# A change to a kernel

A Trainium2 kernel in raw Bass. Each change is traced through the code before it is run; then its result is given, and at the end why.

## The inputs

The reference program's inputs, by name, type and shape:

~~~text
L0_attn_a_x: float32 [4, 1024, 128]
L0_attn_a_Wq: float32 [128, 128]
L0_attn_a_Wk: float32 [128, 128]
L0_attn_a_Wv: float32 [128, 128]
L0_attn_a_Wo: float32 [128, 128]
L0_attn_b_Wq: float32 [128, 128]
L0_attn_b_bq: float32 [128]
L0_attn_b_Wk: float32 [128, 128]
L0_attn_b_bk: float32 [128]
L0_attn_b_Wv: float32 [128, 128]
L0_attn_b_bv: float32 [128]
L0_attn_b_Wa: float32 [16, 128]
L0_attn_b_ba: float32 [16]
L0_attn_b_Wb: float32 [16, 128]
L0_attn_b_bb: float32 [16]
L0_attn_b_conv_q: float32 [128, 1, 4]
L0_attn_b_conv_k: float32 [128, 1, 4]
L0_attn_b_conv_v: float32 [128, 1, 4]
L0_attn_b_Wo: float32 [128, 128]
L0_attn_b_bo: float32 [128]
L0_ffn_gate_w: float32 [128, 8]
L0_ffn_w1: float32 [8, 128, 256]
L0_ffn_w2: float32 [8, 256, 128]
L0_ffn_w3: float32 [8, 128, 256]
~~~

## The kernel

This version passes the check below. Parts that the changes do not touch are left out, as marked.

~~~python
from contextlib import ExitStack
import concourse.bass as bass
from concourse import mybir
F32 = mybir.dt.float32
BF16 = mybir.dt.bfloat16
ALU = mybir.AluOpType
ACT = mybir.ActivationFunctionType
AX = mybir.AxisListType
P = 128
H = 16
D = P // H
B = 4
S = 1024
N = B * S
NT = N // P
TB = S // P
CH = 512
# ... lines 18 to 21 left out
NPART = 3
# ... lines 23 to 26 left out
GH = 4
NQ = H // GH
E, F = 8, 256
# ... lines 30 to 32 left out
    def __init__(self, eng, sem, start=0):
        self.eng, self.sem, self.n = eng, sem, start
    def done(self, ins):
        ins.then_inc(self.sem, 1)
        self.n = self.n + 1
        self.eng.wait_ge(self.sem, self.n)
def wait_used(eng, sem, value):
    if not (isinstance(value, int) and value <= 0):
        eng.wait_ge(sem, value)
def repeat(eng, n, body):
    body(0)
    with eng.Fori(1, n) as i:
        body(i)
# ... lines 46 to 50 left out
class Mem:
    def __init__(self, nc, ctx, phase):
        self.nc, self.ctx, self.phase, self.used = nc, ctx, phase, []
    def sb(self, name, shape, dt=F32):
        return self.ctx.enter_context(self.nc.sbuf_tensor(f"{self.phase}_{name}", shape, dt))
    def ps(self, name, shape, dt=F32):
        return self.ctx.enter_context(self.nc.psum_tensor(f"{self.phase}_{name}", shape, dt))
    def sem(self, name):
        s = self.ctx.enter_context(self.nc.semaphore(f"{self.phase}_{name}"))
        self.used.append(s)
        return s
    def sems(self, name, n):
        return [self.sem(f"{name}{i}") for i in range(n)]
# ... lines 64 to 78 left out
def load_and_turn_weights(nc, g, ins):
    with ExitStack() as ctx:
# ... lines 81 to 96 left out
        s_chain = m.sem("chain")
# ... lines 98 to 120 left out
        def _(pool):
# ... lines 122 to 127 left out
            pool.affine_select(out=g.ident[:, :], in_=g.ident[:, :], compare_op=ALU.not_equal, fill=1.0,
                               base=0, pattern=[[-1, P]], channel_multiplier=1).then_inc(s_id, 1)
            for d in range(D):
                for i, w in enumerate([D / (D - 1), 1.0 / (D - 1)]):
                    v = g.varsel[:, i, 32 * i:32 * i + H]
                    pool.wait_ge(s_sel, 2 * d + i)
                    pool.affine_select(out=v, in_=v, compare_op=ALU.not_equal, fill=w, base=-H * d,
                                       pattern=[[-1, H]], channel_multiplier=1).then_inc(s_sel, 1)
# ... lines 136 to 176 left out
        s_chain = m.sem("chain")
# ... lines 178 to 202 left out
def project_qkv(nc, g, scr):
    with ExitStack() as ctx:
# ... lines 205 to 216 left out
        s_xn = m.sems("xn", 2)
# ... lines 218 to 258 left out
            def body(i, last):
                for p in range(2):
                    if not (last and p == 1):
                        normalise(i + p, 1 - p)
                    wait_used(act, s_out[p], 16 * NDMA * i)
                    for w in range(2):
                        act.wait_ge(s_proj[w][p], i + 1)
                        wait_used(act, s_var[p], i)
                        act.activation(square[w][:, p, :], ps_qk[w][p][:, :], ACT.Square).then_inc(s_sq[w][p], 1)
                        act.activation(parts[w][:, p, 0, :], ps_qk[w][p][:, :], ACT.Copy).then_inc(s_p1[w][p], 1)
                    for w in range(2):
                        act.wait_ge(s_r[w][p], i + 1)
                        act.activation(parts[w][:, p, 1, :], rest[w][:, p, :], ACT.Copy).then_inc(s_p2[w][p], 1)
                    act.wait_ge(s_var[p], i + 1)
                    act.activation(vparts[:, p, 0, :], ps_var[0:48, :], ACT.Copy).then_inc(s_v1[p], 1)
                    act.wait_ge(s_vr[p], i + 1)
                    act.activation(vparts[:, p, 1, :], vrest[:, p, :], ACT.Copy).then_inc(s_v2[p], 1)
# ... lines 276 to 285 left out
            def body(i, last):
                for p in range(2):
                    pe.wait_ge(s_xnT[p], i + 1)
                    for w in range(2):
                        wait_used(pe, s_r[w][p], i)
                        pe.matmul(ps_qk[w][p][:, :], g.wT[:, w, :], xnT[:, p, :], start=True,
                                  stop=True).then_inc(s_proj[w][p], 1)
                    wait_used(pe, s_vout[1 - p], i + p)
                    for t in range(CT):
                        mm = pe.matmul(ps_v[:, t * P:(t + 1) * P], xnT[:, p, t * P:(t + 1) * P], g.wT[:, 2, :],
                                       start=True, stop=True)
                    mm.then_inc(s_v[p], 1)
                    if not (last and p == 1):
                        turn(i + p, 1 - p)
                    wait_used(pe, s_vr[1 - p], i + p)
                    for w in range(2):
                        pe.wait_ge(s_sq[w][p], i + 1)
                        mm = pe.matmul(ps_var[0:48, :], g.varsel[:, w, :], square[w][:, p, :],
                                       start=(w == 0), stop=(w == 1))
                    mm.then_inc(s_var[p], 1)
# ... lines 306 to 339 left out
        def _(sp):
            def store(c):
                i, p = c // 2, c % 2
                tok = slice(c * CH, (c + 1) * CH)
# ... lines 344 to 364 left out
def load_terms(sp, g, scr, b, s, i):
    heads, tok, row = slice(s * GH, (s + 1) * GH), slice(b * S, (b + 1) * S), i * NPART * K1
# ... lines 367 to 376 left out
STRIP = 32
def attend(nc, g, scr):
    with ExitStack() as ctx:
# ... lines 380 to 456 left out
            def body(b, first, last):
                for s in range(NQ):
                    if not (last and s == NQ - 1):
                        max_rows(NQ * b + s + 1, (s + 1) % NQ)
                    if not last:
                        sp.wait_ge(s_prob, 2 * STEPS * (NQ * b + s + 1))
                        load(b + 1, s)
# ... lines 464 to 466 left out
        def _(pe):
            def scores_for_max(b, s, a, k):
# ... lines 469 to 475 left out
                for c in range(P // STRIP):
                    at = qt * P + c * STRIP
# ... lines 478 to 482 left out
            def scores_for_prob(b, s, j):
# ... lines 484 to 489 left out
                for c in range(P // STRIP):
                    at = kt * P + c * STRIP
# ... lines 492 to 532 left out
            def body(b, first, last):
                for s in range(NQ):
                    for i in range(STEPS):
                        a = i + LEAD
                        k, a = (1, a) if a < STEPS else (2, a - STEPS)
                        for half in range(2):
                            if not (last and s + k >= NQ):
                                scores_for_max(*nxt(b, s, k), a, half)
                            scores_for_prob(b, s, 2 * i + half)
                        w = i - PV_LAG
                        if w >= 0:
                            pv(b, s, w // 2, w % 2)
                        elif not (first and s == 0):
                            pv(*prev(b, s), (w + STEPS) // 2, w % 2)
                        if i == PV_LAG + 1 and not (first and s == 0):
                            combine(*prev(b, s), 1)
                        if i == STEPS // 2 + PV_LAG + 1:
                            combine(b, s, 0)
                        if i == STEPS - LEAD + 1 and not (last and s == NQ - 1):
                            turn_max(*nxt(b, s, 1))
# ... lines 553 to 557 left out
        def _(act):
# ... lines 559 to 568 left out
            def take_max(u):
# ... lines 570 to 572 left out
                act.activation(nm_rows[:, :], ps_acc[0][0:STEPS, 0:P], ACT.Copy).then_inc(s_split, 1)
            take_max(0)
            def body(b, first, last):
                for s in range(NQ):
                    u = NQ * b + s
                    for j in range(2 * STEPS):
                        if j == 2 * (STEPS - LEAD + 3) and not (last and s == NQ - 1):
                            take_max(u + 1)
                        if j in (COPY_AT, COPY_AT + 2) and not (first and s == 0):
                            copy_acc(*prev(b, s), 1, (j - COPY_AT) // 2)
                        if j in (STEPS + COPY_AT, STEPS + COPY_AT + 2):
                            copy_acc(b, s, 0, (j - STEPS - COPY_AT) // 2)
                        act.wait_ge(s_prob, 2 * STEPS * u + j + 1)
                        if j % GH == 0 and not (first and s == 0 and j < PROBS):
                            act.wait_ge(s_pv, 4 * TB * u + 2 * ((j - PROBS) // GH + 1))
                        act.activation(probs[:, j % PROBS, :], ps_prob[:, j % 2, :], ACT.Exp).then_inc(s_exp, 1)
# ... lines 589 to 614 left out
            def body(b, first, last):
                for s in range(NQ):
                    for i in range(STEPS):
                        a = i + LEAD
                        k, a = (1, a) if a < STEPS else (2, a - STEPS)
                        if not (last and s + k >= NQ):
                            reduce_max(*nxt(b, s, k), a)
                        if i == PV_LAG + 3 and not (first and s == 0):
                            normalise(*prev(b, s), 1)
                        if i == STEPS // 2 + PV_LAG + 3:
                            normalise(b, s, 0)
            batches(body)
            normalise(last_b, NQ - 1, 1)
def project_out_a(nc, g, ins):
    with ExitStack() as ctx:
# ... lines 630 to 655 left out
        def _(act):
            def take_o(c):
                act.wait_ge(s_turn, c + 1)
                wait_used(act, s_y, c - 1)
                act.activation(oT[:, c % 2, :], ps_t[c % 2][:, :], ACT.Copy).then_inc(s_oT, 1)
            def take_x(c):
                act.wait_ge(s_xturn, c + 1)
                wait_used(act, s_log, c - 1)
                act.activation(xT[:, c % 2, :], ps_x[c % 2][:, :], ACT.Copy).then_inc(s_xT, 1)
# ... lines 665 to 726 left out
            dve.tensor_copy(g.raw[:, :, :], ps_z[:, 0:NT * E].rearrange("p (t e) -> p t e", e=E))
# ... lines 728 to 740 stand in the diff
        wall = g.w_all[:, :, :].rearrange("p e f -> p (e f)")
        xr = m.sb("xr", [P, NT, ROW])
# ... lines 743 to 746 left out
        std = m.sb("std", [P, NT])
# ... lines 748 to 763 stand in the diff
        left = m.sb("left", [P, NT, E])
        at = m.sb("at", [P, NT, E])
# ... lines 766 to 775 left out
        base = m.sb("base", [P, PAIRS])
        slot_f = m.sb("slot_f", [P, NT])
# ... lines 778 to 791 left out
        w_f = m.sb("w_f", [1, NPASS])
# ... lines 793 to 806 stand in the diff
        wbuf = m.sb("wbuf", [P, 3, 2 * F])
        gate = m.sb("gate", [P, 3, F])
# ... lines 809 to 815 stand in the diff
        s_kept = m.sem("x_kept")
        s_eps = m.sem("eps")
        s_var = m.sem("var")
# ... lines 819 to 825 stand in the diff
        s_carry = m.sem("carry")
# ... lines 827 to 834 left out
        s_plan = m.sem("plan")
# ... lines 836 to 851 stand in the diff
        s_up = m.sem("up")
# ... lines 853 to 856 left out
        s_home = m.sems("x_back", NT // BACK)
        block = m.block()
# ... lines 859 to 865 stand in the diff
        def partners(i):
            return slice(i + 1, E) if i % 2 == 0 else slice(E - 1, i, -1)
        def pairs_of(i):
            return slice(ROW0[i], ROW0[i] + E - 1 - i)
# ... lines 870 to 881 stand in the diff
                    some = slice(i * BACK, (i + 1) * BACK)
                    sp.dma_start(g.x[:, some, :], resid_tiles[:, some, :]).then_inc(s_home[i], 16)
        @block.gpsimd
        def _(pool):
            def count_up(t, **kw):
                return pool.iota(t, base=kw.get("base", 0), pattern=kw.get("pattern", [[0, 1]]),
                                 channel_multiplier=kw.get("lanes", 0), allow_small_or_imprecise_dtypes=True)
            count_up(rank[:, :], base=E, pattern=[[-1, E]]).then_inc(s_tables, 1)
            pool.memset(unit[:, :], 1.0).then_inc(s_tables, 1)
            pool.memset(earlier[:, :], 1.0).then_inc(s_earlier, 1)
# ... lines 892 to 898 stand in the diff
            count_up(tile_from[:, :], lanes=P).then_inc(s_tables, 1)
            count_up(tile_to[:, :], base=P, lanes=P).then_inc(s_tables, 1)
            pool.memset(incid[:, :, :], 0.0).then_inc(s_incid, 1)
            pool.wait_ge(s_incid, 1)
            for i in range(E - 1):
                pool.memset(incid[:, i, pairs_of(i)], 1.0).then_inc(s_incid, 1)
                for j, e in enumerate(range(E)[partners(i)]):
# ... lines 906 to 931 stand in the diff
            pe.wait_ge(s_earlier, 2)
            pe.wait_ge(s_chosen, 1)
            pe.matmul(before, earlier[:, :], chosen[:, :], start=True, stop=True)
            pe.matmul(total, g.ones[:, :], chosen[:, :], start=True, stop=True).then_inc(s_pos, 1)
# ... lines 936 to 956 stand in the diff
                pe.wait_ge(s_gT, min(n // 2 + 1, NT))
                pe.wait_ge(s_wb, n + 1)
                wait_used(pe, s_h, n - 2)
                for i in range(2 * MF):
                    mm = pe.matmul(ps_up[n % 3][:, i * P:(i + 1) * P], wbuf[:, n % 3, i * P:(i + 1) * P],
                                   xgT[:, bass.ds(row, P)], start=True, stop=True)
                mm.then_inc(s_up, 1)
            def down(n, at0):
                pe.wait_ge(s_h, n + 1)
                wait_used(pe, s_sum, n - 1)
                for i in range(MF):
                    mm = pe.matmul(ps_y[n % 2][:, 0:P], hT[:, n % 3, i * P:(i + 1) * P],
                                   wall[:, bass.ds(at0 + (2 * F + i * P), P)], start=(i == 0), stop=(i == MF - 1))
# ... lines 970 to 986 stand in the diff
                    turn_rows(n // 2 + 2)
            for n in (NPASS - 2, NPASS - 1):
                down(n, starts.pop(n))
        @block.scalar
        def _(act):
            act.wait_ge(s_eps, 1)
            act.wait_ge(s_var, 1)
            act.activation(std[:, :], var[:, :], ACT.Sqrt, bias=eps[:, :], scale=1.0 / P).then_inc(s_std, 1)
            act.wait_ge(s_nmr, 1)
            for q in range(NPIECE):
                for tile in range(q * PIECE, (q + 1) * PIECE):
                    op = act.activation(xr[:, tile, 0:P], g.x[:, tile, :], ACT.Identity,
                                        bias=g.nmr[:, tile:tile + 1], scale=g.rstd[:, tile:tile + 1])
                op.then_inc(s_xn, 1)
# ... lines 1001 to 1009 stand in the diff
                return act.value_load(w_at[0:1, n:n + 1], min_val=0, max_val=(E - 1) * WE)
# ... lines 1011 to 1015 left out
            act.wait_ge(s_plan, 1)
# ... lines 1017 to 1025 left out
        def _(dve):
            chain = Count(dve, s_chain)
            def also(op):
                op.then_inc(s_chain, 1)
                chain.n = chain.n + 1
# ... lines 1031 to 1044 left out
            def find_best():
                wide = lambda a: a.unsqueeze(2).to_broadcast([P, NT, E])
                ranks = rank[:, :].unsqueeze(1).to_broadcast([P, NT, E])
                for i, src in enumerate((g.raw[:, :, :], left[:, :, :])):
# ... lines 1049 to 1051 left out
                    if i == 0:
                        dve.wait_ge(s_tables, 1)
# ... lines 1054 to 1065 left out
            def count_pairs():
# ... lines 1067 to 1072 left out
                dve.tensor_reduce(chosen[:, :], member[:, :, 1:NT + 1], AX.X, ALU.add).then_inc(s_chosen, 1)
            def weigh():
# ... lines 1075 to 1078 left out
                dve.tensor_tensor(xr[:, :, COL_W:COL_W + E], part[:, 0, :, :], part[:, 1, :, :],
                                  ALU.add).then_inc(s_weight, 1)
            def pair_totals():
                dve.wait_ge(s_pos, 1)
                dve.wait_ge(s_tables, 2)
# ... lines 1084 to 1086 left out
            def experts_of_tiles():
                dve.wait_ge(s_tables, 4)
# ... lines 1089 to 1092 left out
                chain.done(dve.tensor_tensor(hits[:, :, :], incid[:, :, :],
                                             meets[:, :].unsqueeze(1).to_broadcast([P, E, PAIRS]), ALU.mult))
                chain.done(dve.tensor_reduce(needed[:, :], hits[:, :, :], AX.X, ALU.max))
                dve.tensor_tensor_scan(local[:, :], unit[:, 0:E], needed[:, :], 0.0, ALU.mult,
                                       ALU.add).then_inc(s_count, 1)
            def places():
                dve.wait_ge(s_carry, 2)
                chain.done(dve.tensor_tensor_scan(place[:, :, :].rearrange("p k t -> p (k t)"),
                                                  carry[:, :, :].rearrange("p k t -> p (k t)"),
                                                  member[:, :, :].rearrange("p k t -> p (k t)"), 0.0,
# ... lines 1103 to 1108 stand in the diff
                dve.wait_ge(s_count, 1)
                chain.done(dve.scalar_tensor_tensor(out=upto[:, :], in0=local[:, :], scalar=prefix[:, 0:1],
                                                    in1=needed[:, :], op0=ALU.add, op1=ALU.mult))
# ... lines 1112 to 1134 stand in the diff
                chain.done(dve.tensor_scalar(w_f[:, :], ps_exp[:, 0:NPASS], float(E - 1 - (COL_ZERO - COL_W)), float(WE),
# ... lines 1136 to 1148 stand in the diff
            weigh()
            pair_totals()
# ... lines 1151 to 1159 stand in the diff
                dve.tensor_copy(xgT[:, j * P:(j + 1) * P], ps_g[:, j % 4 * P:(j % 4 + 1) * P]).then_inc(s_gT, 1)
            def product(n):
                dve.wait_ge(s_silu, n + 1)
                wait_used(dve, s_y, n - 2)
# ... lines 1164 to 1171 stand in the diff
                dve.scalar_tensor_tensor(out=tile, in0=ps_y[n % 2][:, 0:P], scalar=xs_flat[:, bass.ds(col, 1)],
# ... lines 1173 to 1176 left out
            for n in range(NPASS):
# ... lines 1178 to 1189 left out
def moe_layer(nc, g, ins, scr, phase, layer, norm_next, out=None):
# ... lines 1191 to 1193 left out
def project_conv(nc, g, scr, sumsq):
    with ExitStack() as ctx:
        m = Mem(nc, ctx, "conv")
        HB = S // CH
# ... lines 1198 to 1206 left out
        ps = [m.ps(f"ps{i}", [P, CH]) for i in range(3)]
        ps_g = [m.ps(f"ps_g{i}", [48, CH]) for i in range(HB)]
        ps_s = m.ps("ps_s", [P, 2, TB])
        s_pad = m.sem("padded")
        s_xn = m.sems("xn", HB)
        s_turn = m.sems("turned", HB)
# ... lines 1213 to 1219 left out
        s_y = m.sems("y", 3)
        s_z = m.sems("z", 3)
        s_sq = m.sems("squared", 2)
        s_sum = m.sem("summed")
        s_ss = m.sem("sums_out")
        s_out = m.sems("stored", 3)
# ... lines 1226 to 1232 left out
        def _(pool):
            pool.memset(u[:, :, 0:LEFT], 0.0).then_inc(s_pad, 1)
            pool.wait_ge(s_pad, 1)
            pool.memset(u[:, :, LEFT + S:], 0.0).then_inc(s_pad, 1)
        @block.tensor
        def _(pe):
            def turn(b):
                for i in range(HB):
                    pe.wait_ge(s_xn[i], b + 1)
# ... lines 1242 to 1266 left out
            def body(b, last):
                gates(b)
                if not last:
                    turn(b + 1)
                    project(b + 1)
                sums(b)
            batches(pe, body)
        @block.scalar
        def _(act):
            def normalise(b):
                for i in range(HB):
# ... lines 1278 to 1282 left out
                    ins.then_inc(s_xn[i], 1)
# ... lines 1284 to 1304 left out
            act.wait_ge(s_pad, 2)
            for w in range(3):
                first_silu(0, w)
            def body(b, last):
                if not last:
                    normalise(b + 1)
                gates(b)
                second_silu(b, 0)
                second_silu(b, 1)
                if not last:
                    first_silu(b + 1, 0)
                second_silu(b, 2)
                if not last:
                    first_silu(b + 1, 1)
                    first_silu(b + 1, 2)
            batches(act, body)
        @block.vector
        def _(dve):
# ... lines 1323 to 1339 left out
            def take_sums(b):
                dve.wait_ge(s_sum, b + 1)
                dve.tensor_copy(sumsq[:, :, bass.ds(b * TB, TB)], ps_s[:, :, :]).then_inc(s_ss, 1)
            take_turned(0)
            def body(b, last):
                convolve(b, 0)
                convolve(b, 1)
                if not last:
                    take_turned(b + 1)
                if not (isinstance(b, int) and b == 0):
                    take_sums(b - 1)
                convolve(b, 2)
# ... lines 1352 to 1360 left out
            def body(b, last):
                store_gates(b)
                for w in range(3):
                    sp.wait_ge(s_z[w], b + 1)
                    sp.dma_start(scr.qkv[w][:, bass.ds(b * S, S)], z[:, w, :]).then_inc(s_out[w], 16)
# ... lines 1366 to 1369 left out
L = 8
TH = S // 2
LB = TH // L
R = D // 2
W = P
WB = W // L
NW = S // W
def solve_and_scan(nc, g, scr, sumsq, q_scale, q, k_chan, a_chan):
    with ExitStack() as ctx:
# ... lines 1379 to 1387 left out
        kd = dec_and_windows[:, 2 * D * W:4 * D * W].rearrange("p (p2 e t) -> p p2 e t", p2=2, e=D)
# ... lines 1389 to 1392 left out
        end = m.sb("end", [P, LB])
        xv = m.sb("xv", [P, 2, R, W])
        decay = m.sb("decay", [P, 2, WB])
        St = m.sb("state", [P, R, D])
# ... lines 1397 to 1402 left out
        s_inv = m.sem("inverse_norm")
        s_turn = m.sem("norms_turned")
        s_rows = m.sem("norm_rows")
# ... lines 1406 to 1413 left out
        s_chain = m.sem("chain")
# ... lines 1415 to 1425 left out
        HALF = P // 2
# ... lines 1427 to 1431 left out
        lanes = [(th, b, slice(HALF * th + H * b, HALF * th + H * (b + 1))) for th in range(2) for b in range(B)]
        NL = len(lanes)
        @block.sync
        def _(sp):
# ... lines 1436 to 1448 left out
            def store_u(w):
# ... lines 1450 to 1452 left out
                for dh in range(2):
                    for b in range(B):
                        lane = slice(HALF * dh + H * b, HALF * dh + H * (b + 1))
                        tok = slice(b * S + w * W, b * S + (w + 1) * W)
                        sp.dma_start(scr.u[:, tok].rearrange("(h d) t -> h d t", h=H)[:, dh * R:(dh + 1) * R, :],
                                     xv[lane, p, :, :]).then_inc(s_uout[p], 16)
            def window(w):
                p, t0 = w % 2, w * W % TH
                src = slice(HALF * (w * W // TH), HALF * (w * W // TH + 1))
                tok, blocks = slice(t0, t0 + W), slice(t0 // L, t0 // L + WB)
                return p, src, tok, blocks, [slice(0, HALF), slice(HALF, P)]
            def load_w(w):
                p, src, tok, blocks, both = window(w)
                for dst in both:
                    sp.dma_start(xw[dst, p, :, :], Xw[src, tok, :]).then_inc(s_win[p], 16)
                    sp.dma_start(decay[dst, p, :], end[src, blocks]).then_inc(s_win[p], 16)
            def load_k(w):
                p, src, tok, blocks, both = window(w)
                for dst in both:
                    sp.dma_start(kd[dst, p, :, :], k[src, :, tok]).then_inc(s_win[p], 16)
            def load_v(w):
                p, src, tok, blocks, both = window(w)
                for dh, dst in enumerate(both):
                    sp.dma_start(xv[dst, p, :, :], Xv[src, dh * R:(dh + 1) * R, tok]).then_inc(s_win[p], 16)
# ... lines 1477 to 1485 left out
            for w in range(2, NW):
                store_u(w - 2)
                sp.wait_ge(s_uout[w % 2], 16 * 2 * B * (w // 2))
# ... lines 1489 to 1493 left out
            for p in range(2):
                sp.wait_ge(s_uout[p], 16 * 2 * B * (NW // 2))
# ... lines 1496 to 1498 left out
        def _(pool):
            pool.memset(dec_and_windows[:, :], 1.0).then_inc(s_one, 1)
            pool.wait_ge(s_one, 1)
            pool.memset(St[:, :, :], 0.0).then_inc(s_one, 1)
        @block.tensor
        def _(pe):
            pe.wait_ge(s_inv, 2)
            pe.transpose(ps_norm[0:NT, :], norm[:, 1, :], g.ident[:, :]).then_inc(s_turn, 1)
        @block.vector
        def _(dve):
# ... lines 1509 to 1514 left out
            dve.tensor_copy(norm_rows, ps_norm[0:NT, :]).then_inc(s_rows, 1)
# ... lines 1516 to 1581 left out
            def body(i):
                halves = [slice(r * R // 2, (r + 1) * R // 2) for r in range(2)]
                for p in range(2):
                    dve.wait_ge(s_win[p], 16 * LOADS * (i + 1))
                    for c in range(WB):
                        n = WB * (2 * i + p) + c
                        tok = slice(c * L, (c + 1) * L)
# ... lines 1589 to 1614 left out
        def _(act):
            def body(i):
                for p in range(2):
                    act.wait_ge(s_win[p], 16 * LOADS * (i + 1))
                    for c in range(WB):
                        n = WB * (2 * i + p) + c
                        if c == 0:
                            add_x(p, n, c)
                        wait_used(act, s_step[1], STEP * n)
                        if isinstance(n, int) and n == 0:
                            act.wait_ge(s_one, 2)
                        act.activation(p2[:, :, :, L], St[:, :, :], ACT.Copy, scale=decay[:, p, c:c + 1]
                                       ).then_inc(s_decayed, 1)
                        if c + 1 < WB:
                            add_x(p, n + 1, c + 1)
            act.activation(norm[:, :, :], sumsq[:, :, :], ACT.Sqrt).then_inc(s_norm, 1)
            act.wait_ge(s_rows, 1)
# ... lines 1632 to 1635 left out
            for th, b, lane in lanes:
                act.dma_start(k_scale[lane, :], scr.k_scale.rearrange("(b x t) -> x b t", b=B, x=2)[th, b]
                              .unsqueeze(0).to_broadcast([H, TH])).then_inc(s_ks, 16)
            for th, b, lane in lanes:
                act.dma_start(Xv[lane, :, :], of_half(scr.qkv[2], th, b)).then_inc(s_v, 16)
            act.wait_ge(s_chan, 32)
            act.activation(a_chan[:, :], a_chan[:, :], ACT.Sigmoid)
            def add_x(p, n, c):
                wait_used(act, s_step[1], STEP * (n - 2) + 2)
                act.activation(p1[:, c % 2, :, :, D], xv[:, p, :, c * L:(c + 1) * L], ACT.Copy
                               ).then_inc(s_addend, 1)
            repeat(act, NW // 2, body)
def delta_out(nc, g, scr, q_scale, q, k, a):
    with ExitStack() as ctx:
# ... lines 1650 to 1652 left out
        rowsel = m.sb("rowsel", [P, D])
# ... lines 1654 to 1660 stand in the diff
        xT = m.sb("xT", [P, S])
        ps_k = [m.ps(f"ps_k{p}", [P, S]) for p in range(2)]
        ps_o = m.ps("ps_o", [P, S])
        ps_y = [m.ps(f"ps_y{i}", [P, CT, P]) for i in range(2)]
        s_in = m.sems("loaded", 4)
# ... lines 1666 to 1670 left out
        s_kd = m.sem("kd")
        s_S = m.sem("S")
        s_qS = m.sem("qS")
        s_o = m.sem("o")
# ... lines 1675 to 1684 left out
        def _(sp):
            for b in range(B):
                tok = slice(b * S, (b + 1) * S)
                sp.dma_start(u[:, tok], scr.u[:, tok]).then_inc(s_in[b], 16)
        @block.gpsimd
        def _(pool):
            pool.memset(same[:, :, :], 1.0).then_inc(s_same, 1)
            pool.wait_ge(s_same, 1)
            pool.affine_select(out=same[:, :, :], in_=same[:, :, :], compare_op=ALU.is_ge, fill=0.0, base=0,
                               pattern=[[-D, H], [0, D]], channel_multiplier=1).then_inc(s_same, 1)
            pool.wait_ge(s_same, 2)
            pool.affine_select(out=same[:, :, :], in_=same[:, :, :], compare_op=ALU.is_ge, fill=0.0, base=D - 1,
# ... lines 1697 to 1702 stand in the diff
            pe.wait_ge(s_sel, 2 * D + 1)
# ... lines 1704 to 1710 stand in the diff
                mm.then_inc(s_k, 1)
            def sum_o(b, e):
                n = D * b + e
                pe.wait_ge(s_qS, n + 1)
                if e == 0:
                    wait_used(pe, s_oT, b)
                for i in range(2):
                    mm = pe.matmul(ps_o[:, i * CH:(i + 1) * CH], gather[:, e, :, :].rearrange("p h d -> p (h d)"),
                                   qS[:, e % 2, i * CH:(i + 1) * CH], start=(e == 0), stop=(e == D - 1))
                mm.then_inc(s_o, 1)
# ... lines 1721 to 1757 left out
        def _(dve):
# ... lines 1759 to 1770 left out
            for b in range(B):
                dve.wait_ge(s_in[b], 16)
# ... lines 1773 to 1779 stand in the diff
                for t in range(TB):
                    xt = g.x[:, bass.ds(b * TB + t, 1), :].rearrange("p o c -> p (o c)")
                    ins = dve.scalar_tensor_tensor(out=xt, in0=ps_y[t // CT][:, t % CT, :],
                                                   scalar=q_scale[:, bass.ds(b * TB + t, 1)], in1=xt,
                                                   op0=ALU.mult, op1=ALU.add)
                ins.then_inc(s_add, 1)
# ... lines 1786 to 1807 stand in the diff
            for b in range(B):
                act.wait_ge(s_o, D * (b + 1))
                wait_used(act, s_y, b)
                for i in range(2):
                    ins = act.activation(oT[:, i * CH:(i + 1) * CH], ps_o[:, i * CH:(i + 1) * CH], ACT.Copy)
# ... lines 1813 to 1820 left out
                act.activation(g.raw[:, b * TB:(b + 1) * TB, :], logits.rearrange("p (t e) -> p t e", e=E),
                               ACT.Copy).then_inc(s_raw, 1)
# ... lines 1823 to 1830 left out
def build(nc, ins, out, stop=None):
    g, scr = Shared(), Shared()
    scr.terms = [nc.dram_tensor(f"terms_{w}", (NPART, K1, H, N), BF16, kind="Internal").ap() for w in "qk"]
    scr.qkv = [nc.dram_tensor(f"delta_{w}", (P, N), F32, kind="Internal").ap() for w in "qkv"]
    scr.ab = nc.dram_tensor("delta_ab", (2, H, N), F32, kind="Internal").ap()
    scr.k_scale = nc.dram_tensor("delta_k_scale", (N,), F32, kind="Internal").ap()
    scr.k = nc.dram_tensor("delta_k_normed", (P, N), F32, kind="Internal").ap()
    scr.xg = nc.dram_tensor("expert_rows", (N, ROW), F32, kind="Internal").ap()
    scr.xd = nc.dram_tensor("rows_and_out", (N, P), F32, kind="Internal").ap()
    scr.u = nc.dram_tensor("delta_u", (P, N), F32, kind="Internal").ap()
    with ExitStack() as ctx:
# ... lines 1842 to 1852 left out
        g.gate_w = m.sb("gate_w", [P, E])
# ... lines 1854 to 1860 stand in the diff
        g.stats = m.sb("stats", [P, NT, 6])
# ... lines 1862 to 1914 left out
~~~

## The check

Each version is built for the chip and then run in the instruction-level simulator with its race detector on. The run must end, and the outputs must be finite and agree with the reference within bounds. A version can fail by a data race, a semaphore race, a deadlock, NaN or inf, wrong values, a read of memory that it has not written, or a refusal by the build. The simulator fills memory that was never written with NaN and refuses most reads of bytes that still belong to an earlier tile.

## Change 1, to the kernel above

~~~diff
--- before.py
+++ after.py
@@ -728,13 +728,21 @@
 PAIRS = E * (E - 1) // 2
 ROW0 = [i * (E - 1) - i * (i - 1) // 2 for i in range(E)]
 NPASS = 2 * NT + PAIRS - 1
-COL_W, COL_ZERO, ROW = P, P + 12, 144
+COL_W, COL_ID, COL_ZERO, ROW = P, P + E, P + 12, 144
 PIECE = 4
 NPIECE = NT // PIECE
 NSEM = 8
 BACK = 8
 WE = 3 * F
 ONES_AT = 8
+def two_loads(nc, where, engine):
+    _, values = nc.values_load_multi_w_load_instructions(
+        where, engines=[engine], min_val=0, max_val=max(NT * ROW, E * WE),
+        skip_runtime_bounds_check_because="the plan is made of counts that the shapes bound")
+    return values
+def bounded(nc, value, low, high):
+    return nc.s_assert_within(value, low, high,
+                              skip_runtime_bounds_check_because="the plan is made of counts that the shapes bound")
 def moe(nc, g, ins, scr, phase, layer, norm_next, out=None):
     with ExitStack() as ctx:
         m = Mem(nc, ctx, phase)
@@ -748,16 +756,12 @@
         eps = m.sb("eps", [P, 1])
         earlier = m.sb("earlier", [P, P])
         rank = m.sb("rank", [P, E])
-        lane = m.sb("lane", [P, 1])
         tile_from = m.sb("tile_from", [P, 1])
         tile_to = m.sb("tile_to", [P, 1])
         tile_back = m.sb("tile_back", [P, 1])
         unit = m.sb("unit", [P, NT])
         incid = m.sb("incid", [P, E, PAIRS])
         order = m.sb("order", [P, P])
-        steps = m.sb("steps", [P, NT + 1])
-        low_names = m.sb("low_names", [P, P])
-        tile_no = m.sb("tile_no", [P, NT])
         exp_f = m.sb("exp_f", [P, E])
         tile_b = m.sb("tile_b", [P, 1], BF16)
         exp_b = m.sb("exp_b", [P, E], BF16)
@@ -793,14 +797,10 @@
         c_f = m.sb("c_f", [1, NPASS])
         row_at = m.sb("row_at", [1, NPASS], mybir.dt.int32)
         w_at = m.sb("w_at", [1, NPASS], mybir.dt.int32)
-        c_at = m.sb("c_at", [1, NPASS], mybir.dt.int32)
-        above = m.sb("above", [P, NT, NT + 1])
-        full = m.sb("full", [P, NT])
-        low = m.sb("low", [P, NT])
-        high_hot = m.sb("high_hot", [P, NT, NT])
-        low_hot = m.sb("low_hot", [P, NT, P], BF16)
-        named = m.sb("named", [P, NT, 2 * NT], BF16)
-        ids = m.sb("ids", [P, NT], mybir.dt.uint32)
+        pe_at = m.sb("pe_at", [1, NPASS, 2], mybir.dt.int32)
+        dve_at = m.sb("dve_at", [1, NPASS, 2], mybir.dt.int32)
+        slot = m.sb("slot", [P, NT], mybir.dt.uint32)
+        ids = m.sb("ids", [P, NT, 2], mybir.dt.uint32)
         xs = m.sb("xs", [P, NT, ROW])
         xs_flat = xs[:, :, :].rearrange("p t o -> p (t o)")
         xgT = m.sb("xgT", [P, NT * P])
@@ -809,7 +809,6 @@
         hT = m.sb("hT", [P, 3, MF * P])
         y = m.sb("y", [P, NT * P])
         ps_p = m.ps("ps_p", [P, CH])
-        ps_i = m.ps("ps_i", [P, CH])
         ps_g = m.ps("ps_g", [P, CH])
         ps_up = [m.ps(f"ps_up{i}", [P, 2 * F]) for i in range(3)]
         ps_y = [m.ps(f"ps_y{i}", [P, CH]) for i in range(2)]
@@ -819,7 +818,6 @@
         s_std = m.sem("std")
         s_nmr = m.sem("scales")
         s_xn = m.sem("xn")
-        s_pad = m.sem("row_ends_cleared")
         s_tables = m.sem("tables")
         s_incid = m.sem("incidence")
         s_earlier = m.sem("earlier")
@@ -836,16 +834,11 @@
         s_gap = m.sem("gap")
         s_tanh = m.sem("tanh")
         s_weight = m.sem("weights_in_rows")
-        s_high = m.sem("high_hot")
-        s_lanes = m.sem("lanes_named")
-        s_named = m.sem("tiles_named")
-        s_low = m.sem("low_hot")
-        s_inv = m.sem("inverted")
-        s_ids = m.sem("ids")
-        s_rows = m.sem("rows_stored")
-        s_back = g.s_back
-        s_load = g.s_gathered
-        gathered = NT // NSEM * layer
+        s_ids = m.sem("ids_set")
+        s_slot = m.sem("slots")
+        s_scat, s_back = g.s_scat, g.s_back
+        s_load = m.sems("tile_loaded", NSEM)
+        s_rid = m.sem("row_ids_loaded")
         s_gturn = m.sem("rows_turned")
         s_gT = m.sem("rowsT")
         s_wb = m.sem("weights_copied")
@@ -859,7 +852,6 @@
         before, total = ps_p[:, 0:PAIRS], ps_p[:, PAIRS:2 * PAIRS]
         ps_prefix = ps_p[:, 2 * PAIRS:2 * PAIRS + 1]
         ps_row, ps_exp = ps_p[0:1, P:2 * P], ps_p[0:1, 2 * P:3 * P]
-        ps_lane, ps_tile = ps_i[:, 0:NT], ps_i[:, NT:2 * NT]
         resid = scr.xd if out is None else out.rearrange("b s c -> (b s) c")
         resid_tiles = resid.rearrange("(t p) c -> p t c", p=P)
         landed = 16 * NT * (layer + 1)
@@ -870,12 +862,12 @@
         @block.sync
         def _(sp):
             sp.dma_start(resid_tiles, g.x[:, :, :]).then_inc(s_kept, 16)
-            sp.wait_ge(s_pad, 1)
-            sp.wait_ge(s_weight, 1)
-            for q in range(0, NPIECE, 2):
-                some = slice(q * PIECE, (q + 2) * PIECE)
-                sp.wait_ge(s_xn, q + 2)
-                sp.dma_start(scr.xg.rearrange("(t p) o -> p t o", p=P)[:, some, :], xr[:, some, :]).then_inc(s_rows, 16)
+            sp.wait_ge(s_scat, landed)
+            for t in range(NT):
+                sp.dma_start(xs[:, t, :], scr.xg[t * P:(t + 1) * P, :]).then_inc(s_load[t % NSEM], 16)
+                if t == NSEM:
+                    sp.dma_start(ids[:, :, :], scr.xg.bitcast(mybir.dt.uint32)[:, COL_ID:COL_ID + 2].rearrange(
+                        "(t p) o -> p t o", p=P)).then_inc(s_rid, 16)
             sp.wait_ge(s_back, landed)
             if norm_next:
                 for i in range(NT // BACK):
@@ -892,7 +884,9 @@
             pool.wait_ge(s_earlier, 1)
             pool.affine_select(out=earlier[:, :], in_=earlier[:, :], compare_op=ALU.is_gt, fill=0.0,
                                base=0, pattern=[[1, P]], channel_multiplier=-1).then_inc(s_earlier, 1)
-            pool.memset(xr[:, :, COL_W + E:ROW], 0.0).then_inc(s_pad, 1)
+            pool.iota(xr[:, :, COL_ID:COL_ID + 1].bitcast(mybir.dt.int32), pattern=[[P, NT], [0, 1]], base=0,
+                      channel_multiplier=1).then_inc(s_ids, 1)
+            pool.memset(xr[:, :, COL_ID + 1:ROW], 0.0).then_inc(s_ids, 1)
             pool.memset(carry[:, :, :], 1.0).then_inc(s_carry, 1)
             pool.wait_ge(s_carry, 1)
             pool.memset(carry[:, :, 0:1], 0.0).then_inc(s_carry, 1)
@@ -906,26 +900,23 @@
                     pool.memset(incid[:, e, ROW0[i] + j:ROW0[i] + j + 1], 1.0).then_inc(s_incid, 1)
             count_up(order[:, :], base=1, pattern=[[1, P]]).then_inc(s_tables, 1)
             count_up(exp_f[:, :], base=COL_W - COL_ZERO, pattern=[[1, E]]).then_inc(s_tables, 1)
-            count_up(steps[:, :], pattern=[[P, NT + 1]]).then_inc(s_tables, 1)
             count_up(tile_back[:, :], base=-(NT - 1) * P, lanes=P).then_inc(s_tables, 1)
-            count_up(lane[:, :], lanes=1).then_inc(s_tables, 1)
-            count_up(tile_no[:, :], pattern=[[1, NT]]).then_inc(s_tables, 1)
-            count_up(low_names[:, :], base=1 - P, pattern=[[1, P]]).then_inc(s_tables, 1)
-            pool.wait_ge(s_tables, 11)
+            pool.wait_ge(s_tables, 7)
             pool.tensor_copy(tile_b[:, :], tile_back[:, :]).then_inc(s_tables, 1)
             pool.tensor_copy(exp_b[:, :], exp_f[:, :]).then_inc(s_tables, 1)
             pool.memset(y[:, :], 0.0).then_inc(s_clear, 1)
-            pool.wait_ge(s_rows, 16 * NPIECE // 2)
-            pool.wait_ge(s_ids, 1)
+            pool.wait_ge(s_ids, 2)
+            pool.wait_ge(s_xn, NPIECE)
+            pool.wait_ge(s_weight, 1)
+            pool.wait_ge(s_slot, 1)
             for t in range(NT):
-                if t >= NSEM:
-                    pool.wait_ge(s_load[t % NSEM], 16 * (gathered + t // NSEM))
-                pool.indirect_dma_start(xs[:, t, :], None, scr.xg,
-                                        bass.IndirectOffsetOnAxis(ids[:, t:t + 1], 0)).then_inc(s_load[t % NSEM], 16)
+                pool.indirect_dma_start(scr.xg, bass.IndirectOffsetOnAxis(slot[:, t:t + 1], 0), xr[:, t, :],
+                                        None).then_inc(s_scat, 16)
             pool.wait_ge(s_kept, 16)
+            pool.wait_ge(s_rid, 16)
             for t in range(NT):
                 pool.wait_ge(s_sum, min(2 * t + PAIRS + 1, NPASS))
-                pool.indirect_dma_start(resid, bass.IndirectOffsetOnAxis(ids[:, t:t + 1], 0), y[:, t * P:(t + 1) * P],
+                pool.indirect_dma_start(resid, bass.IndirectOffsetOnAxis(ids[:, t, 0:1], 0), y[:, t * P:(t + 1) * P],
                                         None, compute_op=ALU.add).then_inc(s_back, 16)
         @block.tensor
         def _(pe):
@@ -936,21 +927,14 @@
             pe.wait_ge(s_count, 1)
             pe.matmul(ps_prefix, earlier[:, :], local[:, E - 1:E], start=True, stop=True).then_inc(s_prefix, 1)
             pe.wait_ge(s_turns, 1)
-            pe.wait_ge(s_tables, 13)
+            pe.wait_ge(s_tables, 9)
             for e in range(E):
                 pe.matmul(ps_row, tile_b[:, :], turn_of[:, e, :], start=(e == 0), stop=(e == E - 1))
             for e in range(E):
                 mm = pe.matmul(ps_exp, exp_b[:, e:e + 1], turn_of[:, e, :], start=(e == 0), stop=(e == E - 1))
             mm.then_inc(s_passes, 1)
-            pe.wait_ge(s_lanes, 1)
-            pe.wait_ge(s_named, 1)
-            for t in range(NT):
-                if t % ONES_AT == 0:
-                    pe.wait_ge(s_low, t // ONES_AT + 1)
-                mm = pe.matmul(ps_i[:, 0:2 * NT], low_hot[:, t, :], named[:, t, :], start=(t == 0), stop=(t == NT - 1))
-            mm.then_inc(s_inv, 1)
             def turn_rows(j):
-                pe.wait_ge(s_load[j % NSEM], 16 * (gathered + j // NSEM + 1))
+                pe.wait_ge(s_load[j % NSEM], 16 * (j // NSEM + 1))
                 wait_used(pe, s_gT, j)
                 pe.transpose(ps_g[:, j % 4 * P:(j % 4 + 1) * P], xs[:, j, 0:P], g.ident[:, :]).then_inc(s_gturn, 1)
             def up(n, row):
@@ -970,17 +954,17 @@
                 mm.then_inc(s_y, 1)
             pe.wait_ge(g.s_experts, 16 * 3 * E)
             pe.wait_ge(s_plan, 1)
-            def row_of(n):
-                return pe.value_load(row_at[0:1, n:n + 1], min_val=0, max_val=(NT - 1) * P)
-            def start_of(n):
-                return pe.value_load(w_at[0:1, n:n + 1], min_val=0, max_val=(E - 1) * WE)
-            row, starts = row_of(0), {0: start_of(0)}
+            def addresses(n):
+                at = two_loads(nc, pe_at[0:1, n, :], nc.tensor.engine)
+                return bounded(nc, at[0], 0, (NT - 1) * P), bounded(nc, at[1], 0, (E - 1) * WE)
+            row, start = addresses(0)
+            starts = {0: start}
             turn_rows(0)
             turn_rows(1)
             for n in range(NPASS):
                 up(n, row)
                 if n + 1 < NPASS:
-                    row, starts[n + 1] = row_of(n + 1), start_of(n + 1)
+                    row, starts[n + 1] = addresses(n + 1)
                 if n >= 2:
                     down(n - 2, starts.pop(n - 2))
                 if n % 2 == 0 and n // 2 + 2 < NT:
@@ -1001,9 +985,6 @@
                 if q == 2:
                     act.wait_ge(s_gap, 1)
                     act.activation(tanh[:, :, :], gap[:, :, :], ACT.Tanh, scale=0.5).then_inc(s_tanh, 1)
-            act.wait_ge(s_tables, 11)
-            act.wait_ge(s_high, 1)
-            act.activation(named[:, :, 0:NT], high_hot[:, :, :], ACT.Copy, scale=lane[:, 0:1]).then_inc(s_lanes, 1)
             def copy_weights(n, at0):
                 act.activation(wbuf[:, n % 3, :], wall[:, bass.ds(at0, 2 * F)], ACT.Copy).then_inc(s_wb, 1)
             def start_of(n):
@@ -1103,6 +1084,7 @@
                                                   ALU.mult, ALU.add))
                 chain.done(dve.tensor_tensor(picked[:, :, :], member[:, :, 1:NT + 1], place[:, :, 1:NT + 1], ALU.mult))
                 chain.done(dve.tensor_reduce(slot_f[:, :], picked[:, :, :].rearrange("p k t -> p t k"), AX.X, ALU.add))
+                dve.tensor_scalar(slot[:, :], slot_f[:, :], -1.0, None, ALU.add).then_inc(s_slot, 1)
             def order_passes():
                 dve.wait_ge(s_prefix, 1)
                 chain.done(dve.tensor_copy(prefix[:, :], ps_prefix))
@@ -1112,23 +1094,6 @@
                 dve.wait_ge(s_tables, 5)
                 dve.tensor_tensor(turn_of[:, :, :], order[:, :].unsqueeze(1).to_broadcast([P, E, P]),
                                   upto[:, :].unsqueeze(2).to_broadcast([P, E, P]), ALU.is_equal).then_inc(s_turns, 1)
-            def invert():
-                dve.wait_ge(s_tables, 11)
-                chain.done(dve.tensor_tensor(above[:, :, :], slot_f[:, :].unsqueeze(2).to_broadcast([P, NT, NT + 1]),
-                                             steps[:, :].unsqueeze(1).to_broadcast([P, NT, NT + 1]), ALU.is_gt))
-                dve.tensor_tensor(high_hot[:, :, :], above[:, :, 0:NT], above[:, :, 1:NT + 1],
-                                  ALU.subtract).then_inc(s_high, 1)
-                chain.done(dve.tensor_reduce(full[:, :], above[:, :, 0:NT], AX.X, ALU.add))
-                chain.done(dve.scalar_tensor_tensor(out=low[:, :], in0=full[:, :], scalar=-float(P), in1=slot_f[:, :],
-                                                    op0=ALU.mult, op1=ALU.add))
-                dve.wait_ge(s_high, 1)
-                dve.tensor_tensor(named[:, :, NT:2 * NT], high_hot[:, :, :],
-                                  tile_no[:, :].unsqueeze(2).to_broadcast([P, NT, NT]), ALU.mult).then_inc(s_named, 1)
-                for q in range(0, NT, ONES_AT):
-                    some = [P, ONES_AT, P]
-                    dve.tensor_tensor(low_hot[:, q:q + ONES_AT, :], low_names[:, :].unsqueeze(1).to_broadcast(some),
-                                      low[:, q:q + ONES_AT].unsqueeze(2).to_broadcast(some),
-                                      ALU.is_equal).then_inc(s_low, 1)
             def read_plan():
                 dve.wait_ge(s_passes, 1)
                 also(dve.tensor_scalar(row_at[:, :], ps_row[:, 0:NPASS], float((NT - 1) * P), None, ALU.add))
@@ -1136,13 +1101,12 @@
                                              ALU.min, ALU.mult))
                 also(dve.scalar_tensor_tensor(out=c_f[:, :], in0=row_at[:, :], scalar=ROW / P,
                                               in1=ps_exp[:, 0:NPASS], op0=ALU.mult, op1=ALU.add))
+                also(dve.tensor_copy(pe_at[:, :, 0], row_at[:, :]))
+                also(dve.tensor_copy(dve_at[:, :, 0], row_at[:, :]))
                 chain.done(dve.tensor_scalar(w_at[:, :], w_f[:, :], float((COL_ZERO - COL_W) * WE), None, ALU.add))
-                dve.tensor_scalar(c_at[:, :], c_f[:, :], float(COL_ZERO), None, ALU.add).then_inc(s_plan, 1)
-            def read_ids():
-                dve.wait_ge(s_inv, 1)
-                chain.done(dve.tensor_copy(full[:, :], ps_lane))
-                dve.scalar_tensor_tensor(out=ids[:, :], in0=ps_tile, scalar=float(P), in1=full[:, :],
-                                         op0=ALU.mult, op1=ALU.add).then_inc(s_ids, 1)
+                also(dve.tensor_copy(pe_at[:, :, 1], w_at[:, :]))
+                chain.done(dve.tensor_scalar(dve_at[:, :, 1], c_f[:, :], float(COL_ZERO), None, ALU.add))
+                dve.tensor_copy(w_f[:, :], w_at[:, :]).then_inc(s_plan, 1)
             spreads()
             find_best()
             count_pairs()
@@ -1151,9 +1115,7 @@
             experts_of_tiles()
             places()
             order_passes()
-            invert()
             read_plan()
-            read_ids()
             dve.wait_ge(s_plan, 1)
             def take_rows(j):
                 dve.wait_ge(s_gturn, j + 1)
@@ -1164,8 +1126,8 @@
                 dve.tensor_tensor(hT[:, n % 3, :], gate[:, n % 3, :], ps_up[n % 3][:, F:2 * F],
                                   ALU.mult).then_inc(s_h, 1)
             def add(n):
-                row = dve.value_load(row_at[0:1, n:n + 1], min_val=0, max_val=(NT - 1) * P)
-                col = dve.value_load(c_at[0:1, n:n + 1], min_val=COL_W, max_val=(NT - 1) * ROW + COL_ZERO)
+                at = two_loads(nc, dve_at[0:1, n, :], nc.vector.engine)
+                row, col = bounded(nc, at[0], 0, (NT - 1) * P), bounded(nc, at[1], COL_W, (NT - 1) * ROW + COL_ZERO)
                 dve.wait_ge(s_y, n + 1)
                 wait_used(dve, s_sum, n)
                 tile = y[:, bass.ds(row, P)]
@@ -1654,7 +1616,6 @@
         spread = m.sb("spread", [P, D, P])
         gather = m.sb("gather", [P, D, H, D])
         bo = m.sb("bo", [P, P])
-        kd = m.sb("kd", [P, 2, S])
         St = m.sb("St", [P, 2, S])
         qS = m.sb("qS", [P, 2, S])
         oT = m.sb("oT", [P, S])
@@ -1697,6 +1658,13 @@
                                pattern=[[D, H], [0, D]], channel_multiplier=-1).then_inc(s_same, 1)
             pool.wait_ge(s_same, 3)
             pool.memset(gather[:, :, :, :], 0.0).then_inc(s_same, 1)
+            for b in range(B):
+                for e in range(D):
+                    n = D * b + e
+                    pool.wait_ge(s_S, n + 1)
+                    wait_used(pool, s_o, n - 1)
+                    pool.tensor_tensor(qS[:, e % 2, :], q[:, b * S:(b + 1) * S], St[:, e % 2, :],
+                                       ALU.mult).then_inc(s_qS, 1)
         @block.tensor
         def _(pe):
             pe.matmul(ps_y[0][:, 0, :], g.ones[0:1, :], g.bo_row[:, :], start=True, stop=True).then_inc(s_bo, 1)
@@ -1704,7 +1672,7 @@
             pe.wait_ge(s_bias, 1)
             def spread_k(b, e):
                 n = D * b + e
-                wait_used(pe, s_kd, n - 1)
+                wait_used(pe, s_S, n - 1)
                 for i in range(2):
                     mm = pe.matmul(ps_k[e % 2][:, i * CH:(i + 1) * CH], spread[:, e, :],
                                    k[:, bass.ds(b * S + i * CH, CH)], start=True, stop=True)
@@ -1773,7 +1741,7 @@
             def spread_u(b, e):
                 n = D * b + e
                 dve.wait_ge(s_k, n + 1)
-                dve.tensor_tensor(kd[:, e % 2, :], u[:, bass.ds(b * S, S)], ps_k[e % 2][:, :],
+                dve.tensor_tensor(ps_k[e % 2][:, :], u[:, b * S:(b + 1) * S], ps_k[e % 2][:, :],
                                   ALU.mult).then_inc(s_kd, 1)
             def add(b):
                 dve.wait_ge(s_y, b + 1)
@@ -1786,22 +1754,17 @@
                 dve.wait_ge(s_add, b + 1)
                 for t in range(TB):
                     bn_stats_of(nc, g, b * TB + t)
-            def body(b):
-                tok = bass.ds(b * S, S)
-                spread_u(b, 0)
+            for b in range(B):
+                tok = slice(b * S, (b + 1) * S)
                 for e in range(D):
                     n = D * b + e
+                    spread_u(b, e)
                     dve.wait_ge(s_kd, n + 1)
-                    dve.tensor_tensor_scan(St[:, e % 2, :], a[:, tok], kd[:, e % 2, :], 0.0, ALU.mult,
+                    wait_used(dve, s_qS, n - 1)
+                    dve.tensor_tensor_scan(St[:, e % 2, :], a[:, tok], ps_k[e % 2][:, :], 0.0, ALU.mult,
                                            ALU.add).then_inc(s_S, 1)
-                    if e < D - 1:
-                        spread_u(b, e + 1)
-                    dve.wait_ge(s_S, n + 1)
-                    wait_used(dve, s_o, n - 1)
-                    dve.tensor_tensor(qS[:, e % 2, :], q[:, tok], St[:, e % 2, :], ALU.mult).then_inc(s_qS, 1)
-                    if e == 3 and not (isinstance(b, int) and b == 0):
+                    if e == 3 and b:
                         add(b - 1)
-            repeat(dve, B, body)
             add(B - 1)
         @block.scalar
         def _(act):
@@ -1854,7 +1817,7 @@
         g.w_all = m.sb("w_all", [P, E, 3 * F])
         g.s_experts = m.sem("experts_loaded")
         g.s_load = m.sems("terms_loaded", NQ)
-        g.s_gathered = m.sems("rows_gathered", NSEM)
+        g.s_scat = m.sem("rows_scattered")
         g.s_back = m.sem("rows_added")
         g.gate_c = m.sb("gate_c", [P, E])
         g.raw = g.wT[:, 0:2, :].rearrange("p w (t e) -> p (w t) e", e=E)
~~~

### Trace

1. Hunks in order.
- Constants: `COL_ID` = 136 is added (`COL_W` 128, `COL_ZERO` 140, `ROW` 144), with helpers `two_loads` and `bounded`.
- moe buffers: the one-hot inversion tables go. `pe_at`, `dve_at`, `slot` and a two-column `ids` arrive. PSUM tile `ps_i` goes.
- moe semaphores: `s_ids` now marks row ends, and `s_slot`, `s_rid` and `g.s_scat` are new. `s_load` becomes 8 per-phase semaphores.
- sync: waits for the scatters, then issues 32 loads of `xs` and one of `ids`.
- gpsimd: row ids go into `xr`, rows are scattered to `scr.xg`, and `s_tables` counts shrink.
- tensor: inversion matmuls go, and addresses come from `pe_at`.
- scalar: the `named` write goes.
- vector: `slot` is written, `invert` and `read_ids` go, and `pe_at`/`dve_at` are filled.
- delta_out: `kd` goes, `ps_k` is multiplied in place, the `qS` product moves to gpsimd, and loops over b unroll.
- build: `g.s_gathered` becomes `g.s_scat`.

2. Row layout. Weights fill columns 128..135. The iota writes column 136 as int32 value 128t + p (pattern `[[P, NT], [0, 1]]`, multiplier 1), and the memset clears 137..143. Column `COL_ZERO` 140 is therefore zero, as the padding passes need. The writes are disjoint. Both increment `s_ids`, and `pool.wait_ge(s_ids, 2)` precedes the scatter.

3. Is `slot` complete before use? `slot_f` ends in `chain.done`, then `slot = slot_f - 1` increments `s_slot`. The pool waits for `s_slot` 1, `s_xn` NPIECE and `s_weight` 1 before the first scatter, so together with the `s_ids` wait all three parts of `xr` are covered.

4. `s_tables` count. rank and unit give 2, tile_from and tile_to 4, order 5, exp_f 6, tile_back 7. `pool.wait_ge(s_tables, 7)` matches, the two bf16 copies give 9, and `pe.wait_ge(s_tables, 9)` matches. The vector waits of 1, 2, 4 and 5 keep their meaning.

5. `read_plan`. `also` increments without waiting. `row_at` goes through `also`, then the `w_f` operation goes through `chain.done`, whose wait includes `row_at`. After it come `c_f`, `pe_at[...,0]` and `dve_at[...,0]`. `chain.done` on `w_at` waits for all of these. Then `pe_at[...,1]` from `w_at` and `dve_at[...,1]` from `c_f` are closed by another `chain.done`. The last copy raises `s_plan`, on which tensor, scalar and vector wait. Ranges: 31·128 = 3968, 7·768 = 5376 and 31·144+140 = 4604 lie under the 6144 bound. The load helper itself is not printed, so nothing is concluded from it.

6. Scatter and read back through `scr.xg`. 32 scatters each add 16 to `s_scat`. sync waits for `landed` = 16·32·(layer+1), the full sum, so every increment is needed and no subset can meet it. Source reads and DRAM writes are then ordered before the loads.

7. `ids`. One DMA on its own `s_rid`, waited at 16 before the scatter-add. Words 136 and 137 match `[P, NT, 2]`, and `ids[:, t, 0:1]` takes the id. `s_kept` 16 still precedes the adds into `resid`.

8. `s_load` on sync: `sp.dma_start(xs[:, t, :], ...).then_inc(s_load[t % NSEM], 16)` for t = 0..31, with no wait inside the loop. Semaphore 0 gets t = 0, 8, 16, 24; semaphore 7 gets 7, 15, 23, 31. Can several be in flight? After the single `s_scat` wait nothing holds sync back, so t = 0 and t = 8 are both open.

9. The reader is `pe.wait_ge(s_load[j % NSEM], 16 * (j // NSEM + 1))`. For j = 0 it asks for 16 on semaphore 0. Each DMA delivers 16 increments from 16 engines that finish independently (128 partitions, k = 16). With tile 0 at 13 and tile 8 at 3, the semaphore reads 16 while part of `xs[:, 0, :]` has not landed. The same holds for j = 8 at 32 with help from t = 16. For j = 24 the value is 64, the whole sum, and the wait is sound.

10. Does queue order rescue it? The Trainium skill's DMA page says that completion is not FIFO per issuing engine, and that a wait on a semaphore shared by two in-flight DMAs can pass before the earlier has landed; it asks for one semaphore per in-flight slot. The removed gather loop had `if t >= NSEM: pool.wait_ge(s_load[t % NSEM], ...)`, which held the second user of a semaphore until the first was full. No line replaces it. The first tensor wait, j = 0, can be met by different increments.

11. Does another wait protect `turn_rows(0)`? `s_plan` and `g.s_experts` concern the plan and weights. Neither says anything of the loads. The fault stays open.

12. delta_out, `St` and `qS`. The scan of n writes slot n%2 after `s_qS >= n-1`, meaning products 0..n-2 are done, so the old `St` slot is free. The pool product waits for `s_S >= n+1` and, for its `qS` slot, `s_o >= n-1`, which covers matmul n-2. At n = 2 these are 1, 3 and 1; at n = 31 they are 30, 32 and 30.

13. `ps_k` in place. The tensor engine refills slot n%2 after `s_S >= n-1`, so scan n-2 has read it. `spread_u` waits for `s_k >= n+1`, and the scan waits for `s_kd >= n+1`. Each vector operation has one PSUM tensor input, and the output is fp32. The pool operands `q`, `St` and `qS` are all SBUF, legal for GpSimd. Progress around `add(b-1)` at e = 3 depends partly on unprinted tensor code; at that point scans through e = 3 are issued and the pool can finish their products.

14. Space: `kd`, `named`, `low_hot` and a PSUM tile go while the additions are small, so no space question arises.

15. Weighing. Counts, plan addresses, scatter and delta_out close on printed lines, but for the load helper (step 5) and the unprinted tensor code (step 13). The one fault found is the reuse of eight `s_load` semaphores by 32 unguarded in-flight loads with intermediate waits. It is present in the program's ordering on any schedule, and is met at the first `turn_rows`. The tensor read of `xs` is unordered as a consequence, but the ambiguous wait is its root. The forecast is a semaphore race; the remaining doubt is whether the check treats loads from one queue as ordered.

Verdict before the run: it fails with a semaphore race (chance of passing: 33 in 100).

### Result

The version failed with a semaphore race.

~~~text
SemaphoreRace: SP (I-17846) increments semaphore 220:moe1_moe_tile_loaded0 from 16 to 32 and is not ordered after PE (I-18198)'s wait for it >= 16, which can be met by SP (I-17838) (incremented it to 16) and also by this update: on hardware the wait may pass after either.
~~~

## Trying a fix

Steps 8 to 10 found this fault. The message's 16 to 32 on `moe1_moe_tile_loaded0` likely comes from SP's load t = 8 (I-17846), beside t = 0 (I-17838) and PE's wait in `turn_rows(0)` (I-18198). A repair must put each reuse after the earlier fill; a wait before SP's load does so.

~~~diff
--- before.py
+++ after.py
@@ -865,4 +865,6 @@
             sp.wait_ge(s_scat, landed)
             for t in range(NT):
+                if t >= NSEM:
+                    sp.wait_ge(s_load[t % NSEM], 16 * (t // NSEM))
                 sp.dma_start(xs[:, t, :], scr.xg[t * P:(t + 1) * P, :]).then_inc(s_load[t % NSEM], 16)
                 if t == NSEM:
~~~

Load t now starts only after the t // NSEM earlier loads on its semaphore have landed, so its increments follow those that any earlier wait counted. The waits ask for 16, 32 and 48, which earlier loads alone supply, so no deadlock arises; tensor still asks for 16 to 64. No space is added. The remaining risk is a second fault hidden behind this one, in the row ids, the scatter or the unprinted lines of delta_out. Chance of passing: 86 in 100.

The patched version passed the check.

The run confirms that SP's wait before each reuse of `s_load[t % NSEM]` closes the reported race, and it showed no second fault in the scatter, the row ids or delta_out; it was not run on a chip. The patch cures the fault. With it, at most eight `xs` loads are in flight. The try's "must" is too strict only in that a repair can also remove the sharing; issuing load t only after tensor's wait for load t - 8 would also end the race, but that too puts the reuse after the earlier fill. One semaphore per load, with tensor's wait changed to 16, would remove the sharing too, provided that 24 more of the core's 256 semaphores are free; that was not tried.

## Why change 1 failed

The deciding rule is in the Trainium skill's DMA page: two DMAs in flight may not share a semaphore when a wait counts on only one of them, since the other's early increments can fill the count. An increment that the wait did not count is safe if it is ordered after the wait, or after the increments that the wait counted; load t = 8 was ordered after neither. Before the change, `if t >= NSEM: pool.wait_ge(s_load[t % NSEM], ...)` in the gather loop protected the sharing.

A chip could read stale rows here: the page records stale partitions on trn2 when in-flight DMAs shared a semaphore. This kernel on a chip: not run.

The trace in hindsight. Steps 8 to 10 hold and decided the case. Step 9's sound j = 24 case recounts: 16 · 4 = 64, the whole sum.

The result settles step 15's doubt: loads from one queue do not count as ordered for a semaphore. The patched version keeps the scatter, plan and delta_out changes, so nothing there stops the check.

Step 5 left the load helper open, and step 13 rested partly on unprinted tensor code; the pass closes both for the check only.

To carry over. When a change moves loads to another queue or merges waits, check for each wait below the whole sum that every DMA it does not count is ordered after that wait or after the DMAs it counts, and look for a removed wait that gave this order.
